# Vision-transformer tower: patch tokens, graph mixing, attention and gated expert feed-forward

A Trainium2 kernel in raw Bass, and a series of changes to it. Each change is traced through the code, then its result is given.

The kernel first builds all tokens in `ht` from two streamed cell grids, then works through `G = 16` groups of four images with graph mixing, attention and an eight-expert feed-forward. In the feed-forward the tensor engine's `experts_in` and `experts_out` run `LAG = 3` slots apart; the scalar engine applies the activation and writes its high fp16 part for three slots in four, and the vector engine makes the other high parts and every low part. Each expert's sum gathers in `eo_ps` over four chunks, the vector engine's `weigh` turns it into `tmp[e % 2]` with the gate from `gbc`, and the pool engine adds it to `acc`. The sync engine stores `acc` and broadcasts the next group's gates. Counting semaphores such as `chunk_used`, `tmp_ready`, `acc_step` and `gate_in` order the engines and protect the reused buffers.

## The inputs

The reference program's inputs, by name, type and shape:

~~~text
x: float32 [64, 2, 104, 104]
cls_tok: float32 [1, 1, 128]
L0_tok_gamma: float32 [10, 104, 104]
L0_tok_beta: float32 [10, 104, 104]
L0_tok_W: float32 [128, 10, 8, 8]
L0_tok_b: float32 [128]
L0_attn_x_mark_enc: float32 [32, 128, 4]
L0_attn_x_dec: float32 [32, 64, 128]
L0_attn_x_mark_dec: float32 [32, 64, 4]
L0_attn_edge_index: int32 [2, 1024]
L0_attn_W1: float32 [1, 4]
L0_attn_b1: float32 [4]
L0_attn_W2: float32 [4, 4]
L0_attn_b2: float32 [4]
L0_attn_Wp: float32 [128, 640]
L0_attn_bp: float32 [128]
L0_ffn_ln_g: float32 [128]
L0_ffn_ln_b: float32 [128]
L0_ffn_Wq: float32 [128, 128]
L0_ffn_Wk: float32 [128, 128]
L0_ffn_Wv: float32 [128, 128]
L0_ffn_Wo: float32 [128, 128]
L0_ffn_qn_g: float32 [64]
L0_ffn_kn_g: float32 [64]
L0_ffn_gate_W: float32 [128, 8]
L0_ffn_gate_b: float32 [8]
L0_ffn_W1: float32 [8, 128, 512]
L0_ffn_b1: float32 [8, 512]
L0_ffn_W2: float32 [8, 512, 128]
L0_ffn_b2: float32 [8, 128]
~~~

## The kernel

This version passes the check below. Parts that the changes do not touch are left out, as marked.

~~~python
from contextlib import ExitStack
import concourse.bass as bass
from concourse import mybir
F32 = mybir.dt.float32
F16 = mybir.dt.float16
I32 = mybir.dt.int32
ALU = mybir.AluOpType
ACT = mybir.ActivationFunctionType
AX = mybir.AxisListType
B, C, S = 64, 2, 104
HP, PATCH = 4, 8
NP = S // PATCH
FRAME = S + 2 * HP
NG1 = FRAME // PATCH
SHIFTS = 5
D = 128
TOK = NP * NP + 1
NB = 4
G = B // NB
T = NB * TOK
TH = T // 2
QC = TOK // 2
TILES = T // QC
H, DH = 2, 64
E, FF = 8, 512
CH = FF // D
SLOTS = E * CH
GATE_PARTS = ((0, 1), (1, 4), (4, E))
LAG = 3
NHID, NPART = 3, 4
EPS_TOK, EPS_LN, EPS_L2 = 1e-7, 1e-5, 1e-12
EDGES = 1024
EK = EDGES // 128
STAGE = E * FF // 2
AREA = 23800
LN2_SLOTS = {"cast": 0, "hx": 1, "hx_lo": 2}
GATE_SLOTS = {"turn": 1, "turned": 0}
QK_SLOTS = {"q": 5, "k": 7, "sums": 9, "root0": 9, "root1": 9, "root2": 10, "wide": 12, "cast": 14, "kn": 13}
EARLY_SLOTS = {"fix0": 4, "fix1": 5, "fix2": 7, "fix3": 8, "tok_hi": 10, "mean": 16, "dev": 15, "sq": 17,
               "var": 19, "root0": 19, "root1": 19, "root2": 20, "cast": 23, "xn": 22, "xn_lo": 23, "edges": 27,
               "relu0": 27, "relu1": 28, "relu2": 29, "relu3": 30}
RSQRT_SEED = 0x5F3759DF
W_ROW = 8
MASKED = -1e30
COUNT = C * SHIFTS * S * S
KP = C * PATCH * PATCH
R1, R0 = 4, 4
COL_B1, COL_TB, COL_BP, COL_LNG, COL_LNB, COL_CLS, COL_QN, COL_KN = 0, 32, 33, 34, 35, 36, 37, 38
PACK_A = {"gamma": SHIFTS * NP * NP, "conv_w": SHIFTS * D}
PACK_B = {"beta": SHIFTS * NP * NP, "cols": 39, "scal": 28, "wp": 5 * D, "wv_t": D, "wo": D,
          "wqk": 2 * D, "gate_w": E, "gate_b": E, "b2": E}
def vit_tower(nc, cells1, cells0, pack_a, pack_b, edge, w1, w2, out):
    with ExitStack() as ctx:
        def sb(name, shape, dt=F32):
            return ctx.enter_context(nc.sbuf_tensor(name, shape, dt))
        def sem(name):
            return ctx.enter_context(nc.semaphore(name))
        bank = [ctx.enter_context(nc.psum_tensor(f"pair{i}", [128, 2, 512], F32)) for i in range(4)]
# ... lines 59 to 61 left out
        def flat(pair):
            return pair[:, :, :].rearrange("p b n -> p (b n)")
        def halves(ps):
            return ps[:, :, 0:TH]
        def two(ap):
            return ap.rearrange("p (b n) -> p b n", b=2)
        ht = sb("ht", [128, B * TOK])
# ... lines 69 to 110 left out
        ROOTS = {"qk": slice(0, 4 * TILES), "ln1": slice(4 * TILES, 5 * TILES), "ln2": slice(5 * TILES, 6 * TILES)}
# ... lines 112 to 121 left out
        gate_dram = nc.dram_tensor("gate_scratch", (E, T), F32, kind="Internal").ap()
        at = [0]
        def take(n, whole=area):
            at[0] += n
            return whole[:, at[0] - n:at[0]]
# ... lines 127 to 138 left out
        dev, sq, h1 = take(T), take(T), take(4 * T)
        sqk, fix = h1[:, 0:T], h1[:, T:T + NB * NP * NP]
        xh, qs, kb, sqq = (take(T) for _ in range(4))
        xh_h, xh_l = take(T // 2).bitcast(F16), take(T // 2).bitcast(F16)
        w_at = at[0]
        hid = [take(T) for _ in range(NHID)]
        hh = [take(T // 2).bitcast(F16) for _ in range(NPART)]
        hl = [take(T // 2).bitcast(F16) for _ in range(NPART)]
        gbc = take(E * T)
        vp = gbc[0:QC, 0:NB * 512]
        probs = gbc[0:QC, NB * 512:NB * (512 + 6 * QC)]
        assert NB * (512 + 6 * QC) <= (E - 1) * T
        tmp = [take(T) for _ in range(2)]
        pt = [take(6 * QC) for _ in range(2)]
        k_wide = take(TILES * 128)[0:QC, :]
        y32, acc = take(T), take(T)
        yh, yl = take(T // 2).bitcast(F16), take(T // 2).bitcast(F16)
        assert at[0] <= AREA, at[0]
        staged = [stage_all[:, :], area[:, w_at:w_at + STAGE], area[:, w_at + STAGE:w_at + 3 * STAGE]]
        consts_ready, pack_a_in, pack_b_in, edge_in = map(sem, ("consts_ready", "pack_a_in", "pack_b_in", "edge_in"))
        row1_in = [sem(f"row1_in{k}") for k in range(R1)]
        row0_in = [sem(f"row0_in{k}") for k in range(R0)]
        xsum_done, xsq_done, sqsum_done = map(sem, ("xsum_done", "xsq_done", "sqsum_done"))
        fix_step, fixed = map(sem, ("fix_step", "fixed"))
        whi_done, wlo_done, oh_step = map(sem, ("whi_done", "wlo_done", "oh_step"))
        w_in = [sem(f"w_in{k}") for k in range(3)]
        pe_prep, act_prep, dve_prep, pool_prep = map(sem, ("pe_prep", "act_prep", "dve_prep", "pool_prep"))
        stat_step, act_stat, pe_stat, mul_done = map(sem, ("stat_step", "act_stat", "pe_stat", "mul_done"))
        conv_done, tok_done = map(sem, ("conv_done", "tok_done"))
        mean_ps, dev_ready, sq_ready, var_ps = map(sem, ("mean_ps", "dev_ready", "sq_ready", "var_ps"))
        var_out, root_ready, root_step, root_cast = (
            {kind: sem(f"{n}_{kind}") for kind in ROOTS}
            for n in ("var_out", "root_ready", "root_step", "root_cast"))
        tokh_ready, tokl_ready, xn_ready, xnh_ready, xnl_ready = map(
            sem, ("tokh_ready", "tokl_ready", "xn_ready", "xnh_ready", "xnl_ready"))
        g_ps, h1_ready, gcn_ps, h2_ready = map(sem, ("g_ps", "h1_ready", "gcn_ps", "h2_ready"))
        mean2_ps, dev2_ready, sq2_ready, var2_ps = map(sem, ("mean2_ps", "dev2_ready", "sq2_ready", "var2_ps"))
        hx_ready, hxh_ready, hxl_ready, split_step = map(sem, ("hx_ready", "hxh_ready", "hxl_ready", "split_step"))
        q_ps, q_ready, k_ps, k_ready = map(sem, ("q_ps", "q_ready", "k_ps", "k_ready"))
        ss_ready, ss_ps, wide_ready, kn_ready = map(sem, ("ss_ready", "ss_ps", "wide_ready", "kn_ready"))
        vp_ps, vp_ready, score_ps, max_ready = map(sem, ("vp_ps", "vp_ready", "score_ps", "max_ready"))
        nb_ready, exp_ready, rs_ready, p_ready = map(sem, ("nb_ready", "exp_ready", "rs_ready", "p_ready"))
        pt_ps, pt_ready, pv_ps, y_ready = map(sem, ("pt_ps", "pt_ready", "pv_ps", "y_ready"))
        yh_ready, yl_ready = map(sem, ("yh_ready", "yl_ready"))
        logit_ps, lg_step, lge_ready, gate_step = map(sem, ("logit_ps", "lg_step", "lge_ready", "gate_step"))
        gt_ps, gt_ready, gate_out = map(sem, ("gt_ps", "gt_ready", "gate_out"))
        gate_in = [sem(f"gate_in{n}") for n in range(len(GATE_PARTS))]
        hid_ps_ready, hid_ready, hhi_act, hhi_dve = map(sem, ("hid_ps_ready", "hid_ready", "hhi_act", "hhi_dve"))
        hlo_ready, chunk_used, tmp_ready, acc_step = map(sem, ("hlo_ready", "chunk_used", "tmp_ready", "acc_step"))
        out_done = sem("out_done")
        PREP_PE, PREP_ACT, PREP_DVE = 8, 9, 22
        def col(n):
            return cols[:, n:n + 1]
        def tokens(g):
            return two(ht[:, bass.ds(g * T, T)])
        SCORE = H * 3 * QC
        def score_at(h, c):
            return h * 3 * QC + c * QC, (c + 1) * QC
        def score_ps_at(b):
            return hid_ps[b // 2][0:QC, :, (b % 2) * 3 * QC:(b % 2 + 1) * 3 * QC]
        def hi_on_act(slot):
            return slot % CH > 0
        def his(g, slot):
            return g * (SLOTS - E) + len([n for n in range(slot) if hi_on_act(n)])
        def steps_in(slots, slot):
            return [step for step, n in slots.items() if n == slot]
        def conv_ps(p):
            return (fr_ps, eo_ps)[p % 2]
        block = ctx.enter_context(nc.Block())
        @block.sync
        def _(sp):
            def load1(a):
                if a >= R1:
                    sp.wait_ge(mul_done, SHIFTS * (a - R1 + 1))
                    sp.wait_ge(xsum_done, a - R1 + 2)
                    sp.wait_ge(xsq_done, a - R1 + 2)
                sp.dma_start(row1[a % R1], cells1[a]).then_inc(row1_in[a % R1], 16)
            def load0(p):
                if p >= R0:
                    sp.wait_ge(mul_done, SHIFTS * (p - R0 + 1))
                sp.dma_start(row0[p % R0], cells0[p]).then_inc(row0_in[p % R0], 16)
            load0(0)
            load1(1)
            load1(0)
            for p in range(1, NP):
                load1(p + 1)
                load0(p)
                if p == 1:
                    sp.dma_start(packs["pack_b"][:, :], pack_b).then_inc(pack_b_in, 16)
                if p == W_ROW:
                    sp.wait_ge(pe_prep, PREP_PE)
                    sp.wait_ge(dve_prep, PREP_DVE)
                    sp.dma_start(staged[0], w1[:, 0:STAGE]).then_inc(w_in[0], 16)
            sp.wait_ge(stat_step, 8)
            sp.dma_start(staged[1], w1[:, STAGE:2 * STAGE]).then_inc(w_in[1], 16)
            def gates(g, later=True):
                sp.wait_ge(gt_ready, g + 1)
                sp.dma_start(gate_dram, gt_t[:, :]).then_inc(gate_out, 16)
                sp.wait_ge(gate_out, 16 * (g + 1))
                if later:
                    sp.wait_ge(tmp_ready, g * E)
                for n, (e0, e1) in enumerate(GATE_PARTS):
                    sp.dma_start(gbc[:, e0 * T:e1 * T], gate_dram[e0:e1, :].rearrange("e t -> (e t)")
                                 .partition_broadcast(128)).then_inc(gate_in[n], 16)
            def store(g):
                sp.wait_ge(acc_step, E * (g + 1))
                sp.dma_start(out[:, bass.ds(g * T, T)], acc).then_inc(out_done, 16)
            sp.wait_ge(conv_done, NP)
            sp.dma_start(staged[2], w2).then_inc(w_in[2], 16)
            gates(0, later=False)
            with sp.Fori(1, G - 1) as g:
                store(g - 1)
                gates(g)
            store(G - 2)
            gates(G - 1)
            store(G - 1)
            sp.wait_ge(out_done, 16 * G)
        @block.gpsimd
        def _(pool):
            pool.memset(ident[:, :], 0.0).then_inc(pool_prep, 1)
            pool.memset(mask[:, :], 0.0).then_inc(pool_prep, 1)
            pool.memset(head_m[:, :], 0.0).then_inc(pool_prep, 1)
            pool.iota(iota_f, [[1, D]], base=0, channel_multiplier=0,
                      allow_small_or_imprecise_dtypes=True).then_inc(pool_prep, 1)
            pool.memset(mean_m[:, :], 1.0 / D).then_inc(pool_prep, 1)
            pool.memset(count_m[:, :], 1.0 / COUNT).then_inc(pool_prep, 1)
            for n, v in enumerate((EPS_TOK, EPS_LN, EPS_LN * EPS_LN, EPS_L2)):
                pool.memset(eps[:, n:n + 1], v).then_inc(pool_prep, 1)
            pool.wait_ge(pool_prep, 10)
            for h in range(H):
                pool.memset(head_m[h * DH:(h + 1) * DH, h * DH:(h + 1) * DH], 1.0).then_inc(pool_prep, 1)
            pool.wait_ge(pool_prep, 12)
            pool.affine_select(out=ident[:, :], in_=ident[:, :], compare_op=ALU.not_equal, fill=1.0,
                               base=0, pattern=[[-1, 128]], channel_multiplier=1).then_inc(pool_prep, 1)
            pool.affine_select(out=mask[:, :], in_=mask[:, :], compare_op=ALU.is_ge, fill=MASKED,
                               base=0, pattern=[[-1, QC]], channel_multiplier=1).then_inc(pool_prep, 1)
            pool.memset(mean_16[:, :], 1.0 / D).then_inc(pool_prep, 1)
            pool.wait_ge(pool_prep, 15)
# ... lines 277 to 279 left out
            for a in range(NG1):
# ... lines 281 to 284 left out
                else:
                    pool.wait_ge(xsum_done, a + 1)
                    pool.tensor_tensor(sum_x, sum_x, row1[a % R1], ALU.add).then_inc(xsum_done, 1)
            pool.tensor_tensor(rim_x, rim_x, row1[NP % R1], ALU.add).then_inc(xsum_done, 1)
            def tokens_lo(g):
                pool.wait_ge(tokh_ready, g + 1)
                pool.tensor_tensor(two(part_l), tokens(g), two(part_h), ALU.subtract).then_inc(tokl_ready, 1)
            tokens_lo(0)
            for i in range(2 * E):
                part, first = (i * FF // STAGE, i * FF % STAGE) if i < E else (2, (i - E) * FF)
                pool.wait_ge(w_in[part], 16)
                hi, lo = (w1h, w1l) if i < E else (w2h, w2l)
                w, src = slice((i % E) * FF, (i % E + 1) * FF), staged[part][:, first:first + FF]
                pool.tensor_copy(hi[:, w], src).then_inc(whi_done, 1)
                pool.wait_ge(whi_done, i + 1)
                pool.tensor_tensor(lo[:, w], src, hi[:, w], ALU.subtract).then_inc(wlo_done, 1)
            tokens_lo(1)
            def weigh(g, later=True, ahead=True):
                for e in range(E):
                    pool.wait_ge(tmp_ready, g * E + e + 1)
                    if e == 0:
                        if later:
                            pool.wait_ge(out_done, 16 * g)
                        pool.tensor_tensor(two(acc), two(tmp[0]), tokens(g), ALU.add).then_inc(acc_step, 1)
                    else:
                        pool.wait_ge(acc_step, g * E + e)
                        pool.tensor_tensor(acc, acc, tmp[e % 2], ALU.add).then_inc(acc_step, 1)
                        if e == 1 and ahead:
                            tokens_lo(g + 2)
            weigh(0, later=False)
            with pool.Fori(1, G - 2) as g:
                weigh(g)
            weigh(G - 2, ahead=False)
            weigh(G - 1, ahead=False)
        @block.scalar
        def _(act):
            act.dma_start(packs["pack_a"][:, :], pack_a).then_inc(pack_a_in, 16)
            act.dma_start(edge_i[:, :], edge).then_inc(edge_in, 16)
            def prep_evac(p):
                if p == 2:
                    act.wait_ge(pe_prep, 1)
                    nc.scalar.activation(conv_u[:, :], hid_ps[0][:, 0, 0:NP * NP], ACT.Copy).then_inc(act_prep, 1)
                    nc.scalar.activation(conv_b[:, :], hid_ps[0][:, 1, 0:NP * NP], ACT.Identity,
                                         bias=col(COL_TB)).then_inc(act_prep, 1)
                    act.wait_ge(dve_prep, 1)
                    nc.scalar.activation(deg[:, 1:2], deg[:, 0:1], ACT.Sqrt).then_inc(act_prep, 1)
                if p == 4:
                    act.wait_ge(pe_prep, 4)
                    nc.scalar.activation(adj, hid_ps[0][:, 0, 0:128], ACT.Copy).then_inc(act_prep, 1)
# ... lines 334 to 345 left out
            def squares(a):
                act.wait_ge(row1_in[a % R1], 16 * (a // R1 + 1))
                if a == 0:
                    nc.scalar.activation(sum_sq, row1[0], ACT.Square).then_inc(xsq_done, 1)
                    nc.scalar.activation(rim_sq, row1[0], ACT.Square).then_inc(xsq_done, 1)
                    return
                if a >= 3:
                    act.wait_ge(sqsum_done, a - 2)
                nc.scalar.activation(sq1[a % 2], row1[a % R1], ACT.Square).then_inc(xsq_done, 1)
            def tokens_out(p):
                act.wait_ge(conv_done, p + 1)
                dst = ht[:, :].rearrange("p (b t) -> p t b", t=TOK)[:, 1 + p * NP:1 + (p + 1) * NP, :]
                nc.scalar.activation(dst, flat(conv_ps(p))[:, 0:N0].rearrange("p (j b) -> p j b", b=B),
                                     ACT.Copy).then_inc(tok_done, 1)
# ... lines 360 to 371 left out
            def var_evac(g, kind, ready, n, scale, at):
                act.wait_ge(ready, g + 1)
                nc.scalar.activation(root_in[:, ROOTS[kind]], fr_ps[0:QC, 0, 0:n], ACT.Identity,
                                     bias=eps[0:QC, at:at + 1], scale=scale).then_inc(var_out[kind], 1)
            def early(g, step):
                if step == "tok_hi":
                    act.wait_ge(fixed, NB * (g + 1))
                    nc.scalar.activation(two(part_h), tokens(g), ACT.Copy).then_inc(tokh_ready, 1)
                if step == "sq":
                    act.wait_ge(dev_ready, g + 1)
# ... lines 382 to 389 left out
            def graph(g, step):
                if step == "sq2":
                    act.wait_ge(dev2_ready, g + 1)
                    nc.scalar.activation(sq, dev, ACT.Square).then_inc(sq2_ready, 1)
                if step == "var2":
                    var_evac(g, "ln2", var2_ps, TILES, 1.0 + EPS_LN, 2)
            def queries_keys(g, step):
                if step == "q":
                    act.wait_ge(q_ps, g + 1)
                    nc.scalar.activation(two(sqq), halves(fr_ps), ACT.Square, bias=att_b[:, 0:1]).then_inc(ss_ready, 1)
                    nc.scalar.activation(two(qs), halves(fr_ps), ACT.Identity, bias=att_b[:, 3:4],
                                         scale=gq[:, 1:2]).then_inc(q_ready, 1)
                if step == "k":
                    act.wait_ge(k_ps, g + 1)
                    nc.scalar.activation(two(sqk), halves(fr_ps), ACT.Square, bias=att_b[:, 1:2]).then_inc(ss_ready, 1)
                    nc.scalar.activation(two(kb), halves(fr_ps), ACT.Identity, bias=att_b[:, 1:2]).then_inc(k_ready, 1)
                if step == "sums":
                    var_evac(g, "qk", ss_ps, 4 * TILES, 1.0, 3)
# ... lines 408 to 412 left out
            def values_evac(g, b, later):
                act.wait_ge(vp_ps, g * NB + b + 1)
                if b == 0 and later:
                    act.wait_ge(tmp_ready, g * E - 1)
                nc.scalar.activation(vp[:, b * 512:(b + 1) * 512], hid_ps[b // 2][0:QC, b % 2, :],
                                     ACT.Copy).then_inc(vp_ready, 1)
            def exps(g, b):
                act.wait_ge(nb_ready, g * (NB // 2) + b // 2 + 1)
                for c in range(2):
                    for h in range(H):
                        n = 4 * b + 2 * c + h
                        o0, w = score_at(h, c)
                        nc.scalar.activation(probs[:, b * SCORE + o0:b * SCORE + o0 + w],
                                             score_ps_at(b)[:, h, c * QC:c * QC + w], ACT.Exp,
                                             bias=nbias[:, n:n + 1], scale=rq[:, n:n + 1],
                                             accum_out=sm[:, n:n + 1]).then_inc(exp_ready, 1)
            def y_evac(g, j):
                act.wait_ge(pv_ps, NB * g + 2 * (j + 1))
                nc.scalar.activation(y32[:, j * TH:(j + 1) * TH], hid_ps[0][:, j, 0:TH], ACT.Identity,
                                     bias=att_b[:, 2:3]).then_inc(y_ready, 1)
            def attention(g, later, ahead):
                for b in range(NB):
                    values_evac(g, b, later)
# ... lines 436 to 445 left out
            def experts(g, slot):
                n = g * SLOTS + slot
                act.wait_ge(hid_ps_ready, n + 1)
                if slot >= NHID:
                    act.wait_ge(hlo_ready, n - NHID + 1)
                nc.scalar.activation(two(hid[slot % NHID]), halves(hid_ps[slot % 2]), ACT.Gelu_apprx_tanh,
                                     bias=col(COL_B1 + slot)).then_inc(hid_ready, 1)
                if hi_on_act(slot):
                    if slot >= NPART:
                        act.wait_ge(chunk_used, n - NPART + 1)
                    nc.scalar.activation(two(hh[slot % NPART]), halves(hid_ps[slot % 2]), ACT.Gelu_apprx_tanh,
                                         bias=col(COL_B1 + slot)).then_inc(hhi_act, 1)
            def ffn(g, ahead):
                for slot in range(SLOTS):
                    experts(g, slot)
                    for step in steps_in(LN2_SLOTS, slot):
                        graph(g + 1, step)
                    for step in steps_in(QK_SLOTS, slot):
                        queries_keys(g + 1, step)
                    if ahead:
                        for step in steps_in(EARLY_SLOTS, slot):
                            early(g + 2, step)
# ... lines 468 to 486 left out
        def _(pe):
# ... lines 488 to 527 left out
            def conv(p):
                if p >= 2:
                    pe.wait_ge(tok_done, p - 1)
                for s in range(SHIFTS):
                    pe.wait_ge(mul_done, SHIFTS * p + s + 1)
                    for a, b in ((0, 512), (512, N0)):
                        last = mm(flat(conv_ps(p))[:, a:b], conv_w[:, s * D:(s + 1) * D], xg[p % 2][s][:, a:b],
                                  start=(s == 0), stop=(s == SHIFTS - 1))
                last.then_inc(conv_done, 1)
# ... lines 537 to 542 left out
            def both(lhs, rhs, start=True, stop=True):
                for j in range(2):
                    last = mm(fr_ps[:, j, 0:TH], lhs, rhs[:, j, :], start=start, stop=stop)
                return last
            def of_xn(w_hi, w_lo, stop=True):
                both(w_hi, two(part_h), stop=False)
                both(w_hi, two(part_l), start=False, stop=False)
                return both(w_lo, two(part_h), start=False, stop=stop)
            def means(src):
                for t in range(TILES):
                    last = mm(fr_ps[0:QC, 0, t:t + 1], src[:, t * QC:(t + 1) * QC], mean_m[:, 0:1],
                              start=True, stop=True)
                return last
# ... lines 556 to 600 left out
            def of_hx(c):
                both(wqk_h[:, c:c + D], two(xh_h), stop=False)
                both(wqk_h[:, c:c + D], two(xh_l), start=False, stop=False)
                return both(wqk_l[:, c:c + D], two(xh_h), start=False)
# ... lines 605 to 622 left out
            def values(g, b, later):
                if b == 0 and later:
                    pe.wait_ge(hhi_act, his(g, 0) - 1)
                if b == 2 and later:
                    pe.wait_ge(hhi_act, his(g, 0))
                for k in range(2):
                    t = 2 * b + k
                    for n, (x_part, w_part) in enumerate(((xh_h, wvo_h), (xh_l, wvo_h), (xh_h, wvo_l))):
                        last = mm(hid_ps[b // 2][0:QC, b % 2, k * H * D:(k + 1) * H * D],
                                  x_part[:, t * QC:(t + 1) * QC], w_part[:, :], start=(n == 0), stop=(n == 2))
                last.then_inc(vp_ps, 1)
# ... lines 634 to 650 left out
            def turn_probs(g, b, later):
                pe.wait_ge(p_ready, g * NB + b + 1)
                if b >= 2:
                    pe.wait_ge(pt_ready, g * NB + b - 1)
                elif later:
                    pe.wait_ge(tmp_ready, g * E)
                for n in range(3 * H):
                    last = tr(eo_ps[0:QC, b % 2, n * QC:(n + 1) * QC],
                              probs[:, b * SCORE + n * QC:b * SCORE + (n + 1) * QC], ident[0:QC, 0:QC])
                last.then_inc(pt_ps, 1)
            def weigh(g, b):
                pe.wait_ge(pt_ready, g * NB + b + 1)
                for k in range(2):
                    for h in range(H):
                        v0 = b * 512 + k * H * D + h * D
                        p0 = h * 3 * QC + k * TOK
                        y0 = (b % 2) * TOK
                        last = mm(hid_ps[0][:, b // 2, y0 + k * QC:y0 + TOK], vp[:, v0:v0 + D],
                                  pt[b % 2][0:QC, p0:p0 + TOK - k * QC],
                                  start=(k == 0 and h == 0), stop=(k == 1 and h == H - 1))
                last.then_inc(pv_ps, 1)
            def gates(g, step):
                if step == "turn":
                    pe.wait_ge(gate_step, 3 * (g + 1))
                    for t in range(TILES):
                        b, m = t // NB, t % NB
                        last = tr(eo_ps[0:E, b, m * QC:(m + 1) * QC], gts[:, t * E:(t + 1) * E], ident[0:QC, 0:QC])
                    last.then_inc(gt_ps, 1)
            def attention(g, later, ahead):
                def graph_of(*steps):
                    if ahead:
                        for step in steps:
                            graph(g + 1, step)
# ... lines 684 to 711 left out
                    pe.wait_ge(hhi_act, his(g, slot - 1))
                elif slot >= 2:
                    pe.wait_ge(hid_ready, n - 1)
                w = slice(slot * D, (slot + 1) * D)
                for i, (lhs, rhs) in enumerate(((w1h, yh), (w1h, yl), (w1l, yh))):
                    for j in range(2):
                        last = mm(hid_ps[slot % 2][:, j, 0:TH], lhs[:, w], rhs[:, j * TH:(j + 1) * TH],
                                  start=(i == 0), stop=(i == 2))
                last.then_inc(hid_ps_ready, 1)
            def experts_out(g, m):
                n = g * SLOTS + m
                pe.wait_ge(hlo_ready, n + 1)
                if m == 0:
                    pe.wait_ge(gt_ready, g + 1)
                if m and m % CH == 0:
                    pe.wait_ge(tmp_ready, g * E + m // CH)
                w = slice(m * D, (m + 1) * D)
                for i, (lhs, rhs) in enumerate(((w2h, hh[m % NPART]), (w2h, hl[m % NPART]), (w2l, hh[m % NPART]))):
                    for j in range(2):
                        last = mm(eo_ps[:, j, 0:TH], lhs[:, w], rhs[:, j * TH:(j + 1) * TH],
                                  start=(m % CH == 0 and i == 0), stop=(m % CH == CH - 1 and i == 2))
                last.then_inc(chunk_used, 1)
            def ffn(g, ahead):
                for slot in range(SLOTS + LAG):
                    if slot < SLOTS:
                        experts_in(g, slot)
                        for step in steps_in(LN2_SLOTS, slot):
                            graph(g + 1, step)
                        for step in steps_in(GATE_SLOTS, slot):
                            gates(g, step)
                        for step in steps_in(QK_SLOTS, slot):
                            queries_keys(g + 1, step)
                        if ahead:
                            for step in steps_in(EARLY_SLOTS, slot):
                                early(g + 2, step)
                    else:
                        values(g + 1, slot - SLOTS, True)
                    if slot >= LAG:
                        experts_out(g, slot - LAG)
# ... lines 751 to 775 left out
        def _(dve):
            v = nc.vector
            def prepare(p):
# ... lines 779 to 786 left out
                if p == 2:
                    dve.wait_ge(pe_prep, 2)
                    v.tensor_reduce(deg[:, 0:1], hid_ps[1][:, 0, 0:D], AX.X, ALU.add).then_inc(dve_prep, 1)
                    dve.wait_ge(act_prep, 3)
                    v.reciprocal(deg[:, 2:3], deg[:, 1:2]).then_inc(dve_prep, 1)
                    dve.wait_ge(dve_prep, 2)
                    v.tensor_scalar(adj_n, hid_ps[1][:, 0, 0:D], deg[:, 2:3], None, ALU.mult).then_inc(dve_prep, 1)
                if p == 3:
                    dve.wait_ge(pe_prep, 3)
                    v.tensor_scalar(adj_t[:, :], hid_ps[1][:, 1, 0:D], deg[:, 2:3], None, ALU.mult).then_inc(dve_prep, 1)
                if p == 5:
                    dve.wait_ge(pe_prep, 5)
                    for k in range(4):
                        src = hid_ps[1][:, 0, k * D:(k + 1) * D]
                        for c in range(4):
                            dst, w = gcn_m[:, c * D:(c + 1) * D], scal[:, 8 + 4 * c + k:9 + 4 * c + k]
                            if k == 0:
                                v.tensor_scalar(dst, src, w, None, ALU.mult).then_inc(dve_prep, 1)
                            else:
                                dve.wait_ge(dve_prep, 4 + 4 * (k - 1) + c + 1)
                                v.scalar_tensor_tensor(dst, src, w, dst, ALU.mult, ALU.add).then_inc(dve_prep, 1)
                    dve.wait_ge(act_prep, 7)
                    for n, (src, hi, lo) in enumerate((
# ... lines 810 to 813 left out
                        v.tensor_tensor(lo[:, :], src, hi[:, :], ALU.subtract).then_inc(split_step, 1)
                    v.tensor_scalar(gq[:, 0:1], col(COL_QN), float(DH) ** 0.5, None, ALU.mult).then_inc(dve_prep, 1)
                    dve.wait_ge(dve_prep, 21)
                    v.tensor_tensor(gq[:, 1:2], gq[:, 0:1], col(COL_KN), ALU.mult).then_inc(dve_prep, 1)
            dve.wait_ge(pack_a_in, 16)
            gam_v = gam.rearrange("p (s i j) -> p s i j", s=SHIFTS, i=NP)
            def square_sum(a):
                dve.wait_ge(xsq_done, a + 2)
                if a >= 2:
                    dve.wait_ge(sqsum_done, a - 1)
                v.tensor_tensor(sum_sq, sum_sq, sq1[a % 2], ALU.add).then_inc(sqsum_done, 1)
                if a == NP:
                    v.tensor_tensor(rim_sq, rim_sq, sq1[a % 2], ALU.add).then_inc(sqsum_done, 1)
            for p in range(NP):
                dve.wait_ge(row0_in[p % R0], 16 * (p // R0 + 1))
# ... lines 829 to 831 left out
                for s, (src, c0) in enumerate(((row0[p % R0], 0), (lower, 0), (lower, 1), (upper, 0), (upper, 1))):
# ... lines 833 to 837 left out
                    v.tensor_tensor(xg[p % 2][s].rearrange("p (j b) -> p j b", b=B),
                                    src[:, c0 * B:(c0 + NP) * B].rearrange("p (j b) -> p j b", b=B),
                                    gv, ALU.mult).then_inc(mul_done, 1)
                square_sum(p + 1)
                if p == 2:
# ... lines 843 to 847 left out
            for n, (whole, rim) in enumerate(((sum_x, rim_x), (sum_sq, rim_sq))):
                for a, full, side in ((whole, sums, side_sums), (rim, rims, side_rims)):
                    v.tensor_reduce(full[:, n * B:(n + 1) * B], a.rearrange("p (c b) -> p b c", b=B),
                                    AX.X, ALU.add).then_inc(stat_step, 1)
                    v.tensor_tensor(side[:, n * B:(n + 1) * B], a[:, 0:B], a[:, N1 - B:N1], ALU.add).then_inc(stat_step, 1)
            dve.wait_ge(stat_step, 8)
# ... lines 854 to 909 left out
            def graph(g, step):
                if step == "h2":
                    dve.wait_ge(gcn_ps, g + 1)
                    v.scalar_tensor_tensor(tokens(g), halves(fr_ps), gcn_c[:, 0:1], tokens(g),
                                           ALU.add, ALU.add).then_inc(h2_ready, 1)
                if step == "dev2":
                    dve.wait_ge(mean2_ps, g + 1)
                    dve.wait_ge(h2_ready, g + 1)
                    v.tensor_tensor(two(dev), tokens(g), halves(fr_ps), ALU.subtract).then_inc(dev2_ready, 1)
                if step == "roots2":
                    for n in range(3):
                        roots(g, "ln2", n)
                if step == "hx":
                    dve.wait_ge(root_cast["ln2"], g + 1)
                    v.scalar_tensor_tensor(two(xh), two(dev), col(COL_LNG), halves(fr_ps),
                                           ALU.mult, ALU.mult).then_inc(hx_ready, 1)
                    dve.wait_ge(hx_ready, g + 1)
                    v.tensor_copy(xh_h, xh).then_inc(hxh_ready, 1)
# ... lines 928 to 930 left out
            def queries_keys(g, step):
                if step[:4] == "root":
                    roots(g, "qk", int(step[4]))
                if step == "kn":
                    dve.wait_ge(root_cast["qk"], g + 1)
                    v.tensor_tensor(two(kb), two(kb), halves(fr_ps), ALU.mult).then_inc(kn_ready, 1)
            def maxima(g, m):
                dve.wait_ge(score_ps, g * (NB // 2) + m + 1)
                mx4 = mx[:, 8 * m:8 * m + 8].rearrange("p (i c h) -> p c i h", c=2, h=H)
                ps = hid_ps[m][0:QC, :, 0:2 * 3 * QC].rearrange("p h (i n) -> p i h n", i=2)
                for c in range(2):
                    v.tensor_reduce(mx4[:, c], ps[:, :, :, c * QC:(2 * c + 1) * QC],
                                    AX.X, ALU.max).then_inc(max_ready, 1)
                dve.wait_ge(max_ready, 2 * (g * (NB // 2) + m + 1))
                v.scalar_tensor_tensor(nbias[:, 8 * m:8 * m + 8], mx[:, 8 * m:8 * m + 8], -1.0,
                                       rq[:, 8 * m:8 * m + 8], ALU.mult, ALU.mult).then_inc(nb_ready, 1)
            def normalise(g, b):
                dve.wait_ge(exp_ready, 4 * (g * NB + b + 1))
                v.reciprocal(rs[:, 4 * b:4 * b + 4], sm[:, 4 * b:4 * b + 4]).then_inc(rs_ready, 1)
                dve.wait_ge(rs_ready, g * NB + b + 1)
                for c in range(2):
                    for h in range(H):
                        o0, w = score_at(h, c)
                        p = probs[:, b * SCORE + o0:b * SCORE + o0 + w]
                        n = 4 * b + 2 * c + h
                        last = v.tensor_scalar(p, p, rs[:, n:n + 1], None, ALU.mult)
                last.then_inc(p_ready, 1)
            def turned(g, b):
                dve.wait_ge(pt_ps, g * NB + b + 1)
                if b >= 2:
                    dve.wait_ge(pv_ps, g * NB + b - 1)
                v.tensor_copy(pt[b % 2][0:QC, :], eo_ps[0:QC, b % 2, 0:SCORE]).then_inc(pt_ready, 1)
            def y_parts(g, j):
                half = slice(j * TH, (j + 1) * TH)
                dve.wait_ge(y_ready, 2 * g + j + 1)
                v.tensor_copy(yh[:, half], y32[:, half]).then_inc(yh_ready, 1)
                dve.wait_ge(yh_ready, 2 * g + j + 1)
                v.tensor_tensor(yl[:, half], y32[:, half], yh[:, half], ALU.subtract).then_inc(yl_ready, 1)
            def attention(g, later, ahead):
                maxima(g, 0)
                maxima(g, 1)
# ... lines 972 to 987 left out
                v.tensor_tensor(lg3, eo_ps[0:QC, 0, 0:TILES * E].rearrange("p (t e) -> p t e", e=E),
                                gate_bs.unsqueeze(1).broadcast_to([QC, TILES, E]), ALU.add).then_inc(lg_step, 1)
                dve.wait_ge(lg_step, 3 * g + 1)
                v.tensor_reduce(gm[:, 0:TILES], lg3, AX.X, ALU.max).then_inc(lg_step, 1)
# ... lines 992 to 997 left out
                lge3 = lge[:, :].rearrange("p (t e) -> p t e", e=E)
                v.tensor_reduce(gm[:, TILES:2 * TILES], lge3, AX.X, ALU.add).then_inc(gate_step, 1)
                dve.wait_ge(gate_step, 3 * g + 1)
                v.reciprocal(gm[:, 0:TILES], gm[:, TILES:2 * TILES]).then_inc(gate_step, 1)
                dve.wait_ge(gate_step, 3 * g + 2)
                v.tensor_tensor(gts[:, :].rearrange("p (t e) -> p t e", e=E), lge3,
                                gm[:, 0:TILES].unsqueeze(2).broadcast_to([QC, TILES, E]),
                                ALU.mult).then_inc(gate_step, 1)
                if ahead:
                    roots(g + 1, "ln2", 1)
                    roots(g + 1, "ln2", 2)
            def gates(g, step, later):
                if step == "turned":
                    dve.wait_ge(gt_ps, g + 1)
                    if later:
                        dve.wait_ge(gate_out, 16 * g)
                    v.tensor_copy(two(gt_t[:, :]), halves(eo_ps)[0:E]).then_inc(gt_ready, 1)
            def experts(g, slot):
                n = g * SLOTS + slot
                dve.wait_ge(hid_ready, n + 1)
                if slot >= NPART:
                    dve.wait_ge(chunk_used, n - NPART + 1)
                if hi_on_act(slot):
                    dve.wait_ge(hhi_act, his(g, slot + 1))
                else:
                    v.tensor_copy(hh[slot % NPART], hid[slot % NHID]).then_inc(hhi_dve, 1)
                    dve.wait_ge(hhi_dve, g * E + slot // CH + 1)
                v.tensor_tensor(hl[slot % NPART], hid[slot % NHID], hh[slot % NPART], ALU.subtract).then_inc(hlo_ready, 1)
            def weigh(g, e):
                dve.wait_ge(chunk_used, g * SLOTS + (e + 1) * CH)
                part = [n for n, (e0, e1) in enumerate(GATE_PARTS) if e0 <= e < e1][0]
                dve.wait_ge(gate_in[part], 16 * (g + 1))
                if e >= 2:
                    dve.wait_ge(acc_step, g * E + e - 1)
                v.scalar_tensor_tensor(two(tmp[e % 2]), halves(eo_ps), b2_s[:, e:e + 1],
                                       two(gbc[:, e * T:(e + 1) * T]), ALU.add, ALU.mult).then_inc(tmp_ready, 1)
            def expert_slot(g, slot):
                if slot >= LAG and (slot - LAG) % CH == CH - 1:
                    weigh(g, (slot - LAG) // CH)
                if slot < SLOTS:
                    experts(g, slot)
            def ffn(g, successor=True, ahead=True, later=True):
                for slot in range(SLOTS + LAG):
                    expert_slot(g, slot)
                    for step in steps_in(GATE_SLOTS, slot):
                        gates(g, step, later)
                    if successor:
                        for step in steps_in(LN2_SLOTS, slot):
                            graph(g + 1, step)
                        for step in steps_in(QK_SLOTS, slot):
                            queries_keys(g + 1, step)
                    if ahead:
                        for step in steps_in(EARLY_SLOTS, slot):
                            early(g + 2, step)
            for step in EARLY_SLOTS:
                early(0, step)
            for step in ("h2", "dev2", "roots2", "hx", "hx_lo"):
                graph(0, step)
            for slot in range(SLOTS):
# ... lines 1057 to 1069 left out
def kernel(**inputs):
# ... lines 1071 to 1073 left out
    def a(name):
        return np.asarray(inputs[name])
    def pack(layout, parts):
        for name, n in layout.items():
            assert parts[name].shape == (128, n), name
        return np.ascontiguousarray(np.concatenate([parts[name] for name in layout], axis=1))
# ... lines 1080 to 1083 left out
    def patches(v):
        return v.reshape(SHIFTS, C, NP, PATCH, NP, PATCH).transpose(1, 3, 5, 0, 2, 4).reshape(KP, -1)
    vectors = [a("L0_ffn_b1").reshape(-1, D), a("L0_tok_b"), a("L0_attn_bp"), a("L0_ffn_ln_g"), a("L0_ffn_ln_b"),
               a("cls_tok").reshape(1, D), np.tile(a("L0_ffn_qn_g"), H), np.tile(a("L0_ffn_kn_g"), H)]
# ... lines 1088 to 1091 left out
    pack_b = pack(PACK_B, {
        "beta": patches(a("L0_tok_beta")),
        "cols": np.concatenate([v.reshape(-1, D) for v in vectors]).T,
        "scal": np.tile(np.concatenate(scalars), (128, 1)),
        "wp": a("L0_attn_Wp").reshape(D, D, 5).transpose(1, 2, 0).reshape(D, -1),
        "wv_t": a("L0_ffn_Wv").T, "wo": a("L0_ffn_Wo"), "wqk": np.concatenate([a("L0_ffn_Wq"), a("L0_ffn_Wk")], axis=1),
        "gate_w": a("L0_ffn_gate_W"), "gate_b": np.tile(a("L0_ffn_gate_b"), (128, 1)),
# ... lines 1099 to 1105 left out
    args = [nc.dram_tensor(n, v.shape, mybir.dt.from_np(v.dtype), kind="ExternalInput").ap() for n, v in arrays.items()]
    args.append(nc.dram_tensor("tower_out", (D, B * TOK), F32, kind="ExternalOutput").ap())
# ... lines 1108 to 1111 left out
~~~

## The check

Each version is built for the chip and then run in the instruction-level simulator with its race detector on. The run must end, and the outputs must be finite and agree with the reference within bounds. A version can fail by a data race (a PSUM bank conflict among them), a semaphore race, a deadlock, NaN or inf, wrong values, a read of memory that it has not written, or a refusal by the build. The simulator fills memory that was never written with NaN and refuses most reads of bytes that still belong to an earlier tile.

## Change 1, to the kernel above

~~~diff
--- before.py
+++ after.py
@@ -185,7 +185,7 @@
         gate_in = [sem(f"gate_in{n}") for n in range(len(GATE_PARTS))]
         hid_ps_ready, hid_ready, hhi_act, hhi_dve = map(sem, ("hid_ps_ready", "hid_ready", "hhi_act", "hhi_dve"))
         hlo_ready, chunk_used, tmp_ready, acc_step = map(sem, ("hlo_ready", "chunk_used", "tmp_ready", "acc_step"))
-        out_done = sem("out_done")
+        half_used, half_ready, out_done = map(sem, ("half_used", "half_ready", "out_done"))
         PREP_PE, PREP_ACT, PREP_DVE = 8, 9, 22
         def col(n):
             return cols[:, n:n + 1]
@@ -724,12 +724,16 @@
                 if m == 0:
                     pe.wait_ge(gt_ready, g + 1)
                 if m and m % CH == 0:
-                    pe.wait_ge(tmp_ready, g * E + m // CH)
+                    pe.wait_ge(half_ready, g * E + m // CH)
                 w = slice(m * D, (m + 1) * D)
-                for i, (lhs, rhs) in enumerate(((w2h, hh[m % NPART]), (w2h, hl[m % NPART]), (w2l, hh[m % NPART]))):
-                    for j in range(2):
+                for j in range(2):
+                    if j and m and m % CH == 0:
+                        pe.wait_ge(tmp_ready, g * E + m // CH)
+                    for i, (lhs, rhs) in enumerate(((w2h, hh[m % NPART]), (w2h, hl[m % NPART]), (w2l, hh[m % NPART]))):
                         last = mm(eo_ps[:, j, 0:TH], lhs[:, w], rhs[:, j * TH:(j + 1) * TH],
                                   start=(m % CH == 0 and i == 0), stop=(m % CH == CH - 1 and i == 2))
+                    if j == 0 and m % CH == CH - 1:
+                        last.then_inc(half_used, 1)
                 last.then_inc(chunk_used, 1)
             def ffn(g, ahead):
                 for slot in range(SLOTS + LAG):
~~~

The change makes `experts_out` finish one half of `eo_ps` before the other, waiting on `half_ready` and then `tmp_ready` at each new expert, and raising `half_used` after the first half. Two things are to be checked: whether some instruction raises `half_ready` to `g * E + m // CH`, and whether each half's accumulation in `eo_ps` keeps its `start` and `stop` flags under the new loop order.

At each new expert after the first, `experts_out` executes `pe.wait_ge(half_ready, g * E + m // CH)`. `half_ready` is declared here, and that wait is its only other use: `weigh` still issues one full-width instruction with `.then_inc(tmp_ready, 1)`. For `g = 0, m = 4`, at loop slot 7, the tensor engine needs 1 and the count is 0 for good.

`experts_in` has then run for slots 0 to 7, so `hid_ps_ready` stops at 8, and the scalar engine's `act.wait_ge(hid_ps_ready, n + 1)` for slot 8 needs 9. `hid_ready` ends at 8, while the vector engine's `experts(0, 8)` needs 9. That engine raised `tmp_ready` once, at slot 6; its next `weigh` comes at slot 10, so the pool engine's wait for 2 never passes.

The flags hold. Per half, `start` falls on the first and `stop` on the last of its 12 matmuls, and the halves lie in separate 2048-byte banks. The sums are sound, but the engines deadlock.

Verdict: it deadlocks.

Result: the version deadlocked.

~~~text
DeadlockException: Deadlock detected!
simulate(): machine quiescent with 17 timeline(s) still parked — deadlock:
  The program has branches, so an instruction said to be still to come may never run.
  Core 0: PE is stuck at I-1935 (Matmult, kernel.py:733): half_ready (Sem207) is 0 and must be >= 1. Nothing found on this core adds to it.
  Core 0: DVE is stuck at I-4276 (EventSemaphore, just before kernel.py:1027): hid_ready (Sem199) is 8 and must be >= 9. ACT I-634 (Activation, kernel.py:451) adds 1 on each pass of its loop, and ACT is stuck in that loop at I-688; 95 more instructions would add to it.
[cut]
~~~

## Change 2, to the kernel above

~~~diff
--- before.py
+++ after.py
@@ -185,7 +185,7 @@
         gate_in = [sem(f"gate_in{n}") for n in range(len(GATE_PARTS))]
         hid_ps_ready, hid_ready, hhi_act, hhi_dve = map(sem, ("hid_ps_ready", "hid_ready", "hhi_act", "hhi_dve"))
         hlo_ready, chunk_used, tmp_ready, acc_step = map(sem, ("hlo_ready", "chunk_used", "tmp_ready", "acc_step"))
-        out_done = sem("out_done")
+        half_used, half_ready, out_done = map(sem, ("half_used", "half_ready", "out_done"))
         PREP_PE, PREP_ACT, PREP_DVE = 8, 9, 22
         def col(n):
             return cols[:, n:n + 1]
@@ -724,12 +724,16 @@
                 if m == 0:
                     pe.wait_ge(gt_ready, g + 1)
                 if m and m % CH == 0:
-                    pe.wait_ge(tmp_ready, g * E + m // CH)
+                    pe.wait_ge(half_ready, g * E + m // CH)
                 w = slice(m * D, (m + 1) * D)
-                for i, (lhs, rhs) in enumerate(((w2h, hh[m % NPART]), (w2h, hl[m % NPART]), (w2l, hh[m % NPART]))):
-                    for j in range(2):
+                for j in range(2):
+                    if j and m and m % CH == 0:
+                        pe.wait_ge(tmp_ready, g * E + m // CH)
+                    for i, (lhs, rhs) in enumerate(((w2h, hh[m % NPART]), (w2h, hl[m % NPART]), (w2l, hh[m % NPART]))):
                         last = mm(eo_ps[:, j, 0:TH], lhs[:, w], rhs[:, j * TH:(j + 1) * TH],
                                   start=(m % CH == 0 and i == 0), stop=(m % CH == CH - 1 and i == 2))
+                    if j == 0 and m % CH == CH - 1:
+                        last.then_inc(half_used, 1)
                 last.then_inc(chunk_used, 1)
             def ffn(g, ahead):
                 for slot in range(SLOTS + LAG):
@@ -1024,13 +1028,16 @@
                     dve.wait_ge(hhi_dve, g * E + slot // CH + 1)
                 v.tensor_tensor(hl[slot % NPART], hid[slot % NHID], hh[slot % NPART], ALU.subtract).then_inc(hlo_ready, 1)
             def weigh(g, e):
-                dve.wait_ge(chunk_used, g * SLOTS + (e + 1) * CH)
+                dve.wait_ge(half_used, g * E + e + 1)
                 part = [n for n, (e0, e1) in enumerate(GATE_PARTS) if e0 <= e < e1][0]
                 dve.wait_ge(gate_in[part], 16 * (g + 1))
                 if e >= 2:
                     dve.wait_ge(acc_step, g * E + e - 1)
-                v.scalar_tensor_tensor(two(tmp[e % 2]), halves(eo_ps), b2_s[:, e:e + 1],
-                                       two(gbc[:, e * T:(e + 1) * T]), ALU.add, ALU.mult).then_inc(tmp_ready, 1)
+                for j, done in enumerate((half_ready, tmp_ready)):
+                    if j:
+                        dve.wait_ge(chunk_used, g * SLOTS + (e + 1) * CH)
+                    v.scalar_tensor_tensor(tmp[e % 2][:, j * TH:(j + 1) * TH], eo_ps[:, j, 0:TH], b2_s[:, e:e + 1],
+                                           gbc[:, e * T + j * TH:e * T + (j + 1) * TH], ALU.add, ALU.mult).then_inc(done, 1)
             def expert_slot(g, slot):
                 if slot >= LAG and (slot - LAG) % CH == CH - 1:
                     weigh(g, (slot - LAG) // CH)
~~~

The change splits the hand-over of `eo_ps` between `experts_out` and the vector engine's `weigh` into two halves, adding `half_used` and `half_ready` beside `chunk_used` and `tmp_ready`. Two things are to be checked: whether each half of `eo_ps` is touched by only one of the two engines at a time, and whether `tmp_ready`, raised by the second half alone, covers both halves of `tmp[e % 2]`.

The pairs are `[128, 2, 512]` in `F32`, so the halves `eo_ps[:, j, 0:TH]` lie in separate 2048-byte banks. Half 0 of expert `e` ends in chunk `4e + 3`, where its last matmul raises `half_used` to `g * E + e + 1`, the value `weigh` awaits. Half 1 is read once `chunk_used` is `g * SLOTS + (e + 1) * CH`. The Trainium skill (PSUM — Partial Sum Buffer) says matmuls complete in program order and different banks do not collide. Chunk `4e + 4` rewrites half 0 after `half_ready` and half 1 after `tmp_ready`, both at `g * E + e + 1`. Between groups, `turn_probs` writes `eo_ps` after `tmp_ready` at `g * E`; at `m == 0`, `gt_ready` comes from `turned`, queued behind the last `weigh`. Each bank has one engine at a time.

The two `tmp[e % 2]` writes share the vector engine's strict FIFO queue, as do the four that `p_ready` covers in `normalise`. `tmp_ready` still rises once per expert, behind both halves. Rewrites wait on `acc_step` for `e >= 2`; below 2, `store(g - 1)` awaits `8g` adds ahead of `gates(g)`, whose `gate_in` `weigh` awaits.

Verdict: it passes the check.

Result: the version passed the check.

## Change 3, on top of change 2

~~~diff
--- before.py
+++ after.py
@@ -151,7 +151,7 @@
         tmp = [take(T) for _ in range(2)]
         pt = [take(6 * QC) for _ in range(2)]
         k_wide = take(TILES * 128)[0:QC, :]
-        y32, acc = take(T), take(T)
+        y32 = take(T)
         yh, yl = take(T // 2).bitcast(F16), take(T // 2).bitcast(F16)
         assert at[0] <= AREA, at[0]
         staged = [stage_all[:, :], area[:, w_at:w_at + STAGE], area[:, w_at + STAGE:w_at + 3 * STAGE]]
@@ -184,8 +184,8 @@
         gt_ps, gt_ready, gate_out = map(sem, ("gt_ps", "gt_ready", "gate_out"))
         gate_in = [sem(f"gate_in{n}") for n in range(len(GATE_PARTS))]
         hid_ps_ready, hid_ready, hhi_act, hhi_dve = map(sem, ("hid_ps_ready", "hid_ready", "hhi_act", "hhi_dve"))
-        hlo_ready, chunk_used, tmp_ready, acc_step = map(sem, ("hlo_ready", "chunk_used", "tmp_ready", "acc_step"))
-        half_used, half_ready, out_done = map(sem, ("half_used", "half_ready", "out_done"))
+        hlo_ready, chunk_used, tmp_ready = map(sem, ("hlo_ready", "chunk_used", "tmp_ready"))
+        half_used, half_ready, base_done, out_done = map(sem, ("half_used", "half_ready", "base_done", "out_done"))
         PREP_PE, PREP_ACT, PREP_DVE = 8, 9, 22
         def col(n):
             return cols[:, n:n + 1]
@@ -240,19 +240,20 @@
                 for n, (e0, e1) in enumerate(GATE_PARTS):
                     sp.dma_start(gbc[:, e0 * T:e1 * T], gate_dram[e0:e1, :].rearrange("e t -> (e t)")
                                  .partition_broadcast(128)).then_inc(gate_in[n], 16)
-            def store(g):
-                sp.wait_ge(acc_step, E * (g + 1))
-                sp.dma_start(out[:, bass.ds(g * T, T)], acc).then_inc(out_done, 16)
+            def base(g):
+                sp.wait_ge(h2_ready, g + 1)
+                sp.dma_start(out[:, bass.ds(g * T, T)], ht[:, bass.ds(g * T, T)]).then_inc(base_done, 16)
             sp.wait_ge(conv_done, NP)
             sp.dma_start(staged[2], w2).then_inc(w_in[2], 16)
+            base(0)
             gates(0, later=False)
             with sp.Fori(1, G - 1) as g:
-                store(g - 1)
+                base(g)
                 gates(g)
-            store(G - 2)
+            base(G - 1)
             gates(G - 1)
-            store(G - 1)
-            sp.wait_ge(out_done, 16 * G)
+            sp.wait_ge(base_done, 16 * G)
+            sp.wait_ge(out_done, 16 * E * G)
         @block.gpsimd
         def _(pool):
             pool.memset(ident[:, :], 0.0).then_inc(pool_prep, 1)
@@ -303,14 +304,12 @@
                 for e in range(E):
                     pool.wait_ge(tmp_ready, g * E + e + 1)
                     if e == 0:
-                        if later:
-                            pool.wait_ge(out_done, 16 * g)
-                        pool.tensor_tensor(two(acc), two(tmp[0]), tokens(g), ALU.add).then_inc(acc_step, 1)
-                    else:
-                        pool.wait_ge(acc_step, g * E + e)
-                        pool.tensor_tensor(acc, acc, tmp[e % 2], ALU.add).then_inc(acc_step, 1)
-                        if e == 1 and ahead:
-                            tokens_lo(g + 2)
+                        pool.wait_ge(base_done, 16 * (g + 1))
+                    if e or later:
+                        pool.wait_ge(out_done, 16 * (g * E + e))
+                    pool.dma_start(out[:, bass.ds(g * T, T)], tmp[e % 2], accum_op=ALU.add).then_inc(out_done, 16)
+                    if e == 1 and ahead:
+                        tokens_lo(g + 2)
             weigh(0, later=False)
             with pool.Fori(1, G - 2) as g:
                 weigh(g)
@@ -1032,7 +1031,7 @@
                 part = [n for n, (e0, e1) in enumerate(GATE_PARTS) if e0 <= e < e1][0]
                 dve.wait_ge(gate_in[part], 16 * (g + 1))
                 if e >= 2:
-                    dve.wait_ge(acc_step, g * E + e - 1)
+                    dve.wait_ge(out_done, 16 * (g * E + e - 1))
                 for j, done in enumerate((half_ready, tmp_ready)):
                     if j:
                         dve.wait_ge(chunk_used, g * SLOTS + (e + 1) * CH)
~~~

The change drops `acc`, stores the tokens to `out` by `base(g)`, and adds each expert's `tmp[e % 2]` to `out` by an accumulating DMA. Two things are to be checked: whether `base_done` at `16 * (g + 1)` proves that group `g`'s base store has landed, and whether `weigh` writes `tmp[e % 2]`, for `e` below 2 too, only after the DMA reading it has completed.

`base(g)` adds 16 to `base_done` per group, but `base(g + 1)` can be in flight beside it. Behind `base(g)` on the sync queue come the `gates(g)` broadcasts; both have a slowest dimension of 128, hence 16 engines. The Trainium skill (DMA: Bandwidth & Descriptors) says an engine's semaphore increment lands only after its every earlier write. `weigh` awaits `gate_in` and the pool engine awaits `tmp_ready`, so the base store has landed before the first accumulate.

In group 0 the DMA of `e = 6` reads `tmp[0]` and takes `out_done` from 96 to 112. The vector engine's last wait there, at `e = 7`, is for `16 * (7 - 1) = 96`. Group 1's `e = 0` rewrites `tmp[0]`, and `if e >= 2:` skips the wait.

In the version it starts from, `store(g - 1)` awaited `acc_step` ahead of `gates(g)`. Now `base(1)` and `gates(1)` await only `h2_ready`, `gt_ready`, `gate_out` and `tmp_ready`, none raised by that DMA. The write races with its read; `e = 1` repeats this on `tmp[1]`.

Verdict: it fails with a data race.

Result: the version failed with a data race.

~~~text
RaceCondition: Single-core race (core 0)
WRITE(area) without proper synchronization with prior op READ(area) that updates out_done to 112, but this WRITE only waited on out_done >= 96. The prior op is SDMA packets on SWDGE queue 0 (qPoolDynamic) engines 0,1,2,3,4,5,6,7,8,9,10,11,12,13,14,15 (#6 on engine 0).
Prior Instruction I-333 :  PL DMACopy wait:S[out_done]>=96 out=[dt.float32@tower_out_set:[[10880, 128], [1, 680]]] in=[dt.float32@area_set+17680:[[23800, 128], [1, 680]]] queue=qPoolDynamic mode=Copy oob_is_err=True cce_op=AluOpType.add single_packet=False ant_dge_precooked=False  update:S[out_done]+=16
[cut]
~~~

## Change 4, on top of change 2

~~~diff
--- before.py
+++ after.py
@@ -151,7 +151,7 @@
         tmp = [take(T) for _ in range(2)]
         pt = [take(6 * QC) for _ in range(2)]
         k_wide = take(TILES * 128)[0:QC, :]
-        y32, acc = take(T), take(T)
+        y32 = take(T)
         yh, yl = take(T // 2).bitcast(F16), take(T // 2).bitcast(F16)
         assert at[0] <= AREA, at[0]
         staged = [stage_all[:, :], area[:, w_at:w_at + STAGE], area[:, w_at + STAGE:w_at + 3 * STAGE]]
@@ -184,8 +184,8 @@
         gt_ps, gt_ready, gate_out = map(sem, ("gt_ps", "gt_ready", "gate_out"))
         gate_in = [sem(f"gate_in{n}") for n in range(len(GATE_PARTS))]
         hid_ps_ready, hid_ready, hhi_act, hhi_dve = map(sem, ("hid_ps_ready", "hid_ready", "hhi_act", "hhi_dve"))
-        hlo_ready, chunk_used, tmp_ready, acc_step = map(sem, ("hlo_ready", "chunk_used", "tmp_ready", "acc_step"))
-        half_used, half_ready, out_done = map(sem, ("half_used", "half_ready", "out_done"))
+        hlo_ready, chunk_used, tmp_ready = map(sem, ("hlo_ready", "chunk_used", "tmp_ready"))
+        half_used, half_ready, base_done, out_done = map(sem, ("half_used", "half_ready", "base_done", "out_done"))
         PREP_PE, PREP_ACT, PREP_DVE = 8, 9, 22
         def col(n):
             return cols[:, n:n + 1]
@@ -240,19 +240,18 @@
                 for n, (e0, e1) in enumerate(GATE_PARTS):
                     sp.dma_start(gbc[:, e0 * T:e1 * T], gate_dram[e0:e1, :].rearrange("e t -> (e t)")
                                  .partition_broadcast(128)).then_inc(gate_in[n], 16)
-            def store(g):
-                sp.wait_ge(acc_step, E * (g + 1))
-                sp.dma_start(out[:, bass.ds(g * T, T)], acc).then_inc(out_done, 16)
+            def base(g):
+                sp.wait_ge(h2_ready, g + 1)
+                if g:
+                    sp.wait_ge(out_done, 16 * (E * (g - 1) + 1))
+                sp.dma_start(out[:, g * T:(g + 1) * T], ht[:, g * T:(g + 1) * T]).then_inc(base_done, 16)
             sp.wait_ge(conv_done, NP)
             sp.dma_start(staged[2], w2).then_inc(w_in[2], 16)
-            gates(0, later=False)
-            with sp.Fori(1, G - 1) as g:
-                store(g - 1)
-                gates(g)
-            store(G - 2)
-            gates(G - 1)
-            store(G - 1)
-            sp.wait_ge(out_done, 16 * G)
+            for g in range(G):
+                base(g)
+                gates(g, later=g > 0)
+            sp.wait_ge(base_done, 16 * G)
+            sp.wait_ge(out_done, 16 * E * G)
         @block.gpsimd
         def _(pool):
             pool.memset(ident[:, :], 0.0).then_inc(pool_prep, 1)
@@ -303,19 +302,14 @@
                 for e in range(E):
                     pool.wait_ge(tmp_ready, g * E + e + 1)
                     if e == 0:
-                        if later:
-                            pool.wait_ge(out_done, 16 * g)
-                        pool.tensor_tensor(two(acc), two(tmp[0]), tokens(g), ALU.add).then_inc(acc_step, 1)
-                    else:
-                        pool.wait_ge(acc_step, g * E + e)
-                        pool.tensor_tensor(acc, acc, tmp[e % 2], ALU.add).then_inc(acc_step, 1)
-                        if e == 1 and ahead:
-                            tokens_lo(g + 2)
-            weigh(0, later=False)
-            with pool.Fori(1, G - 2) as g:
-                weigh(g)
-            weigh(G - 2, ahead=False)
-            weigh(G - 1, ahead=False)
+                        pool.wait_ge(base_done, 16 * (g + 1))
+                    if e or later:
+                        pool.wait_ge(out_done, 16 * (g * E + e))
+                    pool.dma_start(out[:, g * T:(g + 1) * T], tmp[e % 2], accum_op=ALU.add).then_inc(out_done, 16)
+                    if e == 1 and ahead:
+                        tokens_lo(g + 2)
+            for g in range(G):
+                weigh(g, later=g > 0, ahead=g < G - 2)
         @block.scalar
         def _(act):
             act.dma_start(packs["pack_a"][:, :], pack_a).then_inc(pack_a_in, 16)
@@ -1032,7 +1026,7 @@
                 part = [n for n, (e0, e1) in enumerate(GATE_PARTS) if e0 <= e < e1][0]
                 dve.wait_ge(gate_in[part], 16 * (g + 1))
                 if e >= 2:
-                    dve.wait_ge(acc_step, g * E + e - 1)
+                    dve.wait_ge(out_done, 16 * (g * E + e - 1))
                 for j, done in enumerate((half_ready, tmp_ready)):
                     if j:
                         dve.wait_ge(chunk_used, g * SLOTS + (e + 1) * CH)
~~~

The change replaces `acc` with a base store and accumulating DMAs into `out`, unrolls the sync and pool group loops, and makes `base(g)` wait on `out_done`. Two things are to be checked: whether at the start of each later group `weigh` writes `tmp[0]` and `tmp[1]` only after the previous group's DMAs have read them, and whether `base_done` at `16 * (g + 1)` proves that `base(g)` has landed.

In group 0 the DMAs of `e = 6` and `e = 7` read `tmp[0]` and `tmp[1]`, taking `out_done` to 112 and then 128. The vector engine's last wait on it in that group, at `e = 7`, is for `16 * (7 - 1) = 96`, which counts experts 0 to 5. In group 1, `if e >= 2:` skips the wait for `e = 0`, which leaves `half_used` and `gate_in` as the waits of `weigh` ahead of its first write. `half_used` is raised by matmuls, which await neither DMA. `gate_in` follows `base(1)`, which awaits `out_done` at 16, and `gates(1)`, which awaits `gt_ready`, `gate_out` and `tmp_ready`; 16 proves just the first DMA. The write of `tmp[0]` is unordered against the DMA of `e = 6`, and `e = 1` has the same gap on `tmp[1]`, met second.

`base(g)` for `g > 0` awaits `16 * (E * (g - 1) + 1)`, the first accumulate of group `g - 1`, which the pool engine issued after `base_done` reached `16 * g`. Two base stores never overlap, so `16 * (g + 1)` is the full count of `base(g)`. That place holds, but the rewrite of `tmp[0]` is a data race.

Verdict: it fails with a data race.

Result: the version failed with a data race.

~~~text
RaceCondition: Single-core race (core 0)
WRITE(area) without proper synchronization with prior op READ(area) that updates out_done to 112, but this WRITE only waited on out_done >= 96. The prior op is SDMA packets on SWDGE queue 0 (qPoolDynamic) engines 0,1,2,3,4,5,6,7,8,9,10,11,12,13,14,15 (#6 on engine 0).
Prior Instruction I-446 :  PL DMACopy wait:S[out_done]>=96 out=[dt.float32@tower_out_set:[[10880, 128], [1, 680]]] in=[dt.float32@area_set+17680:[[23800, 128], [1, 680]]] queue=qPoolDynamic mode=Copy oob_is_err=True cce_op=AluOpType.add single_packet=False ant_dge_precooked=False  update:S[out_done]+=16
[cut]
~~~
